# A change to a kernel

A Trainium2 kernel in Tile for eight cores. Each change is traced through the code before it is run; then its result is given, and at the end why.

## The inputs

From the reference program:

~~~python
kernel_name = 'mk_vit_tower_d1_tok_img256_r4_7624f6'
~~~

The reference program's inputs, by name, type and shape, before any split over the cores:

~~~text
x: bfloat16 [4, 64, 64, 64]
L0_tok_conv1_w: bfloat16 [16, 64]
L0_tok_conv1_b: bfloat16 [16]
L0_tok_bn_gamma: bfloat16 [16]
L0_tok_bn_beta: bfloat16 [16]
L0_tok_bn_mean: bfloat16 [16]
L0_tok_bn_var: bfloat16 [16]
L0_tok_conv2_w: bfloat16 [9, 16]
L0_tok_conv2_b: bfloat16 [9]
L0_attn_Wq: bfloat16 [64, 64]
L0_attn_bq: bfloat16 [64]
L0_attn_Wk: bfloat16 [64, 64]
L0_attn_bk: bfloat16 [64]
L0_attn_Wv: bfloat16 [64, 64]
L0_attn_bv: bfloat16 [64]
L0_attn_Wo: bfloat16 [64, 64]
L0_attn_bo: bfloat16 [64]
L0_ffn_gate_w: bfloat16 [64, 8]
L0_ffn_gate_b: bfloat16 [8]
L0_ffn_w1: bfloat16 [8, 64, 256]
L0_ffn_b1: bfloat16 [8, 256]
L0_ffn_w2: bfloat16 [8, 256, 64]
L0_ffn_b2: bfloat16 [8, 64]
~~~

## The kernel

This version passes the check below.

~~~python
import numpy as np
import ml_dtypes
import concourse.bass as bass
import concourse.tile as tile
from concourse import mybir
from concourse.libnrt import PhysicalAddress, logical_to_physical_core_id
from concourse.replica_groups import get_dma_mask_from_physical
F32 = mybir.dt.float32
BF = mybir.dt.bfloat16
AF = mybir.ActivationFunctionType
OP = mybir.AluOpType
AX = mybir.AxisListType
ET = mybir.EngineType
G = [list(range(8))]
BIG = 1.0e20
CAP = 2560
def input_shard_spec():
    return {"x": (("core_a", "core_b"), None, None, None)}
def _route(arm, r):
    me = arm.logical
    p = logical_to_physical_core_id(me - me % 8 + r, arm.node_id_4)
    q = PhysicalAddress.from_phys(p)
    return q.pnc, q.rid, get_dma_mask_from_physical(int(arm) % 128, p)
def _mask_between(arm, src, dst):
    base = arm.logical - arm.logical % 8
    a = logical_to_physical_core_id(base + src, arm.node_id_4)
    b = logical_to_physical_core_id(base + dst, arm.node_id_4)
    return get_dma_mask_from_physical(a, b)
def _consts():
    p = np.arange(128)
    ident = np.eye(128, dtype=np.float32)
    key = (p % 32) * 4 + p // 32
    lt = (key[:, None] < key[None, :]).astype(np.float32)
    bdiag = (p[:, None] // 32 == p[None, :] // 32).astype(np.float32)
    tie = np.zeros((128, 128), np.float32)
    tie[:, 0:8] = 8 - np.arange(8)[None, :]
    tie[0:8, 8:16] = np.eye(8)
    tie[0:8, 16:24] = -BIG * (1 - np.eye(8))
    tie[0, 32] = 1.0
    cen = np.eye(128, dtype=np.float32)
    cen[63, 0:64] -= 1.0
    cen[127, 64:128] -= 1.0
    sel = np.zeros((2, 64, 4, 2, 64), np.float32)
    for e in range(8):
        sel[:, e, e // 2, e % 2, :] = 1.0
    spread = np.zeros((128, 128), np.float32)
    for o in range(17):
        spread[o, o::32] = 1.0
    return np.concatenate([ident, bdiag, spread, tie, lt, cen, sel.reshape(128, 512)], axis=1).astype(ml_dtypes.bfloat16)
def kernel(tc, ins, outs):
    nc = tc.nc
    V, S, T, P = nc.vector, nc.scalar, nc.tensor, nc.gpsimd
    mm = T.matmul
    out = outs[0]
    cst_d = nc.inline_tensor(_consts(), name="cst_d")
    before = (np.arange(8)[None, :] < np.arange(8)[:, None]).astype(np.float32)
    bef_d = nc.inline_tensor(before.astype(ml_dtypes.bfloat16), name="bef_d")
    with (
        tc.sbuf_pool(name="sb", bufs=1) as sb,
        tc.sbuf_pool(name="wk", bufs=2) as wk,
        tc.psum_pool(name="ps", bufs=1) as ps,
    ):
        def t(shape, dt, name):
            return sb.tile(shape, dt, name=name)
        def psS():
            return ps.tile([128, 1024], F32, name="Sx", tag="S", bufs=2)
        def psH(shape=(128, 512), dt=F32):
            return ps.tile(list(shape), dt, name="Hx", tag="H", bufs=2)
        UY = ps.tile([128, 1024], F32, name="UY")
        region = tc.manual_schedule(engines={ET.PE, ET.Activation, ET.DVE, ET.Pool, ET.SP})
        region.__enter__()
        S.preload_act_table_set("natural_log_exp_and_others")
        xin = ins["x"]
        xc = t([64, 4, 2, 512], BF, "xc")
        xcv = xin[0].rearrange("c (q g r) w -> c q g (r w)", q=4, g=2)
        xo = t([128, 18, 64], BF, "xo")
        par = t([32, 14], BF, "par")
        w1T = t([64, 32], BF, "w1T")
        cst = t([128, 1280], BF, "cst")
        V.memset(w1T[:], 0.0)
        V.memset(par[:], 0.0)
        V.memset(par[:, 0:1], 1.0)
        V.memset(par[:, 4:5], 1.0)
        warm = t([128, 512], BF, "warm")
        V.memset(warm[:], 0.0)
        V.memset(xo[0:32, 0:1, :], 0.0)
        V.memset(xo[96:128, 17:18, :], 0.0)
        def col(v):
            return v[:].unsqueeze(1)
        nc.sync.dma_start(out=xc[:, :, 0, :], in_=xcv[:, :, 0, :])
        S.dma_start(out=w1T[:, 0:16], in_=ins["L0_tok_conv1_w"].rearrange("o c -> c o"))
        nc.sync.dma_start(out=xc[:, :, 1, :], in_=xcv[:, :, 1, :])
        S.dma_start(out=cst[:, 0:512], in_=cst_d[:, 0:512])
        for k, nm in enumerate(("bn_var", "bn_gamma", "bn_mean", "conv1_b", "bn_beta")):
            (P if k % 2 else S).dma_start(out=par[0:16, k:k + 1], in_=col(ins["L0_tok_" + nm]))
        S.dma_start(out=par[0:16, 5:14], in_=ins["L0_tok_conv2_w"].rearrange("k o -> o k"))
        P.dma_start(out=par[16:17, 5:14], in_=ins["L0_tok_conv2_b"][:].unsqueeze(0))
        pid = nc.sync.partition_id()
        chan = bass.ds((pid % 2) * 32, 32)
        for q in range(4):
            lo, hi = q * 16 - 1, q * 16 + 17
            a, b = max(lo, 0), min(hi, 64)
            nc.sync.dma_start(
                out=xo[q * 32:q * 32 + 32, a - lo:a - lo + b - a, :],
                in_=xin[0, chan, a:b, :])
        wqkv = t([64, 3, 64], BF, "wqkv")
        bqkv = t([64, 3, 1], BF, "bqkv")
        for k, nm in enumerate("qkv"):
            nc.sync.dma_start(out=wqkv[:, k, :], in_=ins["L0_attn_W" + nm][:, :])
            P.dma_start(out=bqkv[:, k, :], in_=col(ins["L0_attn_b" + nm]))
        wo = t([64, 64], BF, "wo")
        nc.sync.dma_start(out=wo[:], in_=ins["L0_attn_Wo"][:, :])
        bo_bc = t([128, 64], BF, "bo_bc")
        nc.sync.dma_start(out=bo_bc[:], in_=ins["L0_attn_bo"][:].unsqueeze(0).to_broadcast([128, 64]))
        ident = cst[:, 0:128]
        bdiag = cst[:, 128:256]
        tie = cst[:, 384:392]
        nc.sync.dma_start(out=cst[:, 512:1280], in_=cst_d[:, 512:1280])
        lt = cst[:, 512:640]
        cen = cst[:, 640:768]
        sel = cst[:, 768:1280].rearrange("p (k m) -> p k m", k=4)
        gw = t([128, 8], BF, "gw")
        for h in range(2):
            nc.sync.dma_start(out=gw[64 * h:64 * h + 64], in_=ins["L0_ffn_gate_w"][:, :])
        w1 = t([128, 4, 256], BF, "w1")
        w1s = t([128, 4, 256], BF, "w1s")
        w1v = ins["L0_ffn_w1"].rearrange("(k e) d f -> e d k f", e=2)
        b1v = ins["L0_ffn_b1"].rearrange("(k e) f -> e k f", e=2)
        for h in range(2):
            nc.sync.dma_start(out=w1[64 * h:64 * h + 64], in_=w1v[h])
        w2 = t([128, 2, 8, 64], BF, "w2")
        for c in range(2):
            nc.sync.dma_start(out=w2[:, c], in_=ins["L0_ffn_w2"][:, c * 128:c * 128 + 128, :].rearrange("e f d -> f e d"))
        b2p = t([128, 64], BF, "b2p")
        P.memset(b2p[:], 0.0)
        nc.sync.dma_start(out=b2p[0:8, :], in_=ins["L0_ffn_b2"][:, :])
        bef = t([128, 8], BF, "bef")
        nc.sync.dma_start(out=bef[:], in_=bef_d[bass.ds(pid, 1), :].to_broadcast([128, 8]))
        eps = t([128, 1], F32, "eps")
        V.memset(eps[:], 1e-5)
        Yt = t([128, 16, 66], BF, "Yt")
        V.memset(Yt[:, :, 0:1], 0.0)
        V.memset(Yt[:, :, 65:66], 0.0)
        ones = t([128, 128], BF, "ones")
        P.memset(ones[:], 1.0)
        nhalf = t([128, 16], F32, "nhalf")
        V.memset(nhalf[:], -0.5)
        e0 = t([64, 1], F32, "e0")
        xx = t([128, 2, 2, 512], BF, "xx")
        xkv = [xx[:, g, 0, :].rearrange("p (t w) -> p t w", w=64) for g in range(2)]
        for g in range(2):
            V.memset(xkv[g][:, :, 63:64], 1.0)
        wrm = psS()
        for k in range(16):
            mm(wrm[:, (k % 2) * 512:(k % 2) * 512 + 512], warm[:, 0:128], warm[:], start=True, stop=True)
        spf = t([32, 128], F32, "spf")
        V.tensor_copy(spf[:], cst[0:32, 256:384])
        lnp = t([32, 4], F32, "lnp")
        S.activation(lnp[:, 2:3], par[:, 0:1], AF.Ln, bias=eps[0:32])
        S.activation(lnp[:, 3:4], lnp[:, 2:3], AF.Exp, scale=-0.5)
        tb = t([32, 1], F32, "tb")
        V.tensor_sub(tb[:], par[:, 3:4], par[:, 2:3])
        V.tensor_mul(lnp[:, 0:1], lnp[:, 3:4], par[:, 1:2])
        V.scalar_tensor_tensor(lnp[:, 1:2], tb[:], lnp[:, 0:1], par[:, 4:5], op0=OP.mult, op1=OP.add)
        psb = psH()
        mm(psb[:, 0:2], spf[:], lnp[:, 0:2], start=True, stop=True)
        pc2 = psH()
        mm(pc2[:, 0:9], cst[0:32, 256:384], par[:, 5:14], start=True, stop=True)
        sbias = t([128, 2], F32, "sbias")
        V.tensor_copy(sbias[:], psb[:, 0:2])
        c2s = t([128, 9], F32, "c2s")
        V.tensor_copy(c2s[:], pc2[:, 0:9])
        stat = t([128, 9, 128], BF, "stat")
        pconv = psS()
        for g in range(2):
            for q in range(4):
                mm(pconv[q * 32:q * 32 + 32, g * 512:g * 512 + 512], w1T[:], xc[:, q, g, :],
                   start=True, stop=True, tile_position=(0, q * 32))
        for g in range(2):
            S.activation(Yt[:, g * 8:g * 8 + 8, 1:65],
                         pconv[:, g * 512:g * 512 + 512].rearrange("p (r w) -> p r w", w=64),
                         AF.Relu, bias=sbias[:, 1:2], scale=sbias[:, 0:1])
        for i in range(3):
            V.tensor_tensor(stat[:, 3 * i:3 * i + 3, :], c2s[:, 3 * i:3 * i + 3].unsqueeze(2).to_broadcast([128, 3, 128]),
                            bdiag.unsqueeze(1).to_broadcast([128, 3, 128]), op=OP.mult)
        V.tensor_copy(e0[:], cst[0:64, 0:1])
        hps = [UY[:, 0:512], UY[:, 512:1024]]
        hv = [hps[k].rearrange("p (t w) -> p t w", w=64) for k in range(2)]
        TAPS = ((0, 1), (2,), (3, 4), (5,), (6, 7), (8,))
        wds, prs = {}, {}
        def wd_mm(n):
            if n >= 12:
                return
            g, taps = n // 6, TAPS[n % 6]
            wds[n] = psS() if len(taps) == 2 else psH()
            for z, k in enumerate(taps):
                j = k % 3
                mm(wds[n][:, z * 512:z * 512 + 512], stat[:, k, :],
                   Yt[:, 8 * g:8 * g + 8, 2 - j:66 - j], start=True, stop=True)
        def xrow(g, k):
            i = k // 3
            return xo[:, i + 8 * g:i + 8 * g + 8, :].rearrange("p r w -> p (r w)")
        def inv_mul(n):
            g, m = n // 6, n % 6
            taps = TAPS[m]
            wd = wds.pop(n)
            pr = wk.tile([128, 2, 8, 64], BF, name="pr", bufs=6)
            prs[n] = pr
            prf = pr[:].rearrange("p z r w -> p z (r w)")
            if len(taps) == 1:
                V.tensor_tensor(prf[:, 0], xrow(g, taps[0]), wd[:], op=OP.mult)
                return
            wb = wk.tile([128, 2, 512], BF, name="wb", bufs=3)
            S.activation(wb[:].rearrange("p z f -> p (z f)"), wd[:], AF.Copy)
            if m == 2:
                P.tensor_tensor(prf[:, 0], xrow(g, taps[0]), wb[:, 0], op=OP.mult)
                V.tensor_tensor(prf[:, 1], xrow(g, taps[1]), wb[:, 1], op=OP.mult)
            else:
                V.tensor_tensor(prf, xrow(g, taps[0]).unsqueeze(1).to_broadcast([128, 2, 512]), wb[:], op=OP.mult)
            if m == 4:
                V.tensor_tensor(pr[:], pr[:], prs[n - 4][:], op=OP.add)
        def inv_acc(g, k, start=False, stop=False):
            j = k % 3
            m = [m for m in range(6) if k in TAPS[m]][0]
            pr = prs[6 * g + m][:, TAPS[m].index(k)]
            ho = hv[g]
            if j == 1:
                mm(ho, ident, pr, start=start, stop=stop, skip_group_check=True)
            elif j == 0:
                mm(ho[:, :, 1:64], ident, pr[:, :, 0:63], start=start, stop=stop, skip_group_check=True)
            else:
                mm(ho[:, :, 0:63], ident, pr[:, :, 1:64], start=start, stop=stop, skip_group_check=True)
        def inv_step(n):
            g, m = n // 6, n % 6
            inv_mul(n)
            wd_mm(n + 4)
            if m == 0 and g == 1:
                inv_acc(0, 8, stop=True)
            if m == 2:
                inv_acc(g, 2, start=True)
            if m == 3:
                inv_acc(g, 4)
            if m == 4:
                inv_acc(g, 5)
                inv_acc(g, 3)
            if m == 5:
                inv_acc(g, 6)
                inv_acc(g, 7)
                if g == 1:
                    inv_acc(1, 8, stop=True)
        h0b = t([128, 16, 64], F32, "h0b")
        hsb = t([128, 16, 64], F32, "hsb")
        xcq = t([128, 8, 64], F32, "xcq")
        lnt = {}
        def ln_stats(g):
            st = t([128, 8, 6], F32, f"st{g}")
            for k in range(8):
                V.bn_stats(st[:, k, :], hps[g][:, k * 64:k * 64 + 64])
            ms, d, va, rs, nm, lv = (t([128, 8], F32, f"{x}{g}") for x in ("ms", "dl", "va", "rs", "nm", "lv"))
            V.tensor_sub(d[:], st[:, :, 1], st[:, :, 4])
            V.tensor_add(va[:], st[:, :, 2], st[:, :, 5])
            V.scalar_tensor_tensor(d[:], d[:], 0.25, d[:], op0=OP.mult, op1=OP.mult)
            V.scalar_tensor_tensor(va[:], va[:], 1.0 / 64.0, d[:], op0=OP.mult, op1=OP.add)
            S.activation(lv[:], va[:], AF.Ln, bias=eps[:])
            S.activation(rs[:], lv[:], AF.Exp, scale=-0.5)
            V.tensor_add(ms[:], st[:, :, 1], st[:, :, 4])
            V.scalar_tensor_tensor(xcq[:, 4:8], ms[:, 4:8].unsqueeze(2).to_broadcast([128, 4, 64]), -0.5, hv[g][:, 4:8, :], op0=OP.mult, op1=OP.add)
            V.scalar_tensor_tensor(nm[:], ms[:], -0.5, rs[:], op0=OP.mult, op1=OP.mult)
            V.tensor_tensor(xkv[g][:, 4:8, 0:63], xcq[:, 4:8, 0:63], rs[:, 4:8].unsqueeze(2).to_broadcast([128, 4, 63]), op=OP.mult)
            for k in range(4):
                S.activation(xkv[g][:, k, 0:63], hv[g][:, k, 0:63], AF.Identity, bias=nm[:, k:k + 1], scale=rs[:, k:k + 1])
        def keep_h(g):
            S.activation(hsb[:, 8 * g:8 * g + 8, :], hv[g], AF.Copy)
            P.tensor_tensor(h0b[:, 8 * g:8 * g + 8, :], hsb[:, 8 * g:8 * g + 8, :], bo_bc[:].unsqueeze(1).to_broadcast([128, 8, 64]), op=OP.add)
        qT = t([128, 16, 128], BF, "qT")
        qTv = qT[:].rearrange("p (u h) k -> p h u k", h=2)
        xTv = [xx[:, g, 1, :].rearrange("p (u k) -> p u k", k=128) for g in range(2)]
        def turn(g):
            ptx = psH((128, 1024), BF)
            for u in range(4):
                T.transpose(ptx[:, u * 128:u * 128 + 128], xx[:, g, 0, u * 128:u * 128 + 128], ident)
            V.tensor_copy(xx[:, g, 1, :], ptx[:, 0:512])
        def query(g):
            for h in range(2):
                pq = psH()
                mm(pq[:], aT[64 * h:64 * h + 64, :], xTv[g][64 * h:64 * h + 64], start=True, stop=True)
                o, i = qTv[:, h, 4 * g:4 * g + 4, :], pq[:].rearrange("p (u k) -> p u k", k=128)
                if h:
                    S.activation(o, i, AF.Copy)
                else:
                    V.tensor_copy(o, i)
        xx2 = t([128, 2, 2, 512], BF, "xx2")
        def swap(g):
            with tc.collective(replica_groups=G, shared_outs=[xx2[:, g]], sems=1, stream=f"x{g}") as cc:
                for arm in tc.SwitchCoreId([ET.Pool]):
                    pnc, rid, msk = _route(arm, arm.logical % 8 ^ 1)
                    cc.remote_dma(xx2[:, g], xx[:, g], remote_sem=cc.sems[0], pid=pnc, routing_id=rid, dma_engine_mask=msk)
                cc.wait_inc(cc.sems[0], bin(msk).count("1"), acquire=[xx2[:, g]])
        def XK(s, q):
            return (xx, xx2)[s][:, q // 8, 0, (q % 8) * 64:(q % 8) * 64 + 64]
        def XT(s, u):
            return (xx, xx2)[s][:, u // 4, 1, (u % 4) * 128:(u % 4) * 128 + 128]
        wf = t([64, 3, 64], F32, "wf")
        wkm = t([64, 64], F32, "wkm")
        aT = t([128, 128], BF, "aT")
        wov = t([128, 65], BF, "wov")
        mq = t([128, 2], BF, "mq")
        def weights_qk():
            P.tensor_tensor(wf[:], wqkv[:], wqkv[:, :, 63:64].to_broadcast([64, 3, 64]), op=OP.subtract)
            P.tensor_copy(wkm[:], wf[:, 1, :])
            P.tensor_copy(wf[:, 0, 63:64], bqkv[:, 0, :])
            P.tensor_copy(wkm[:, 63:64], bqkv[:, 1, :])
            P.tensor_copy(wf[:, 2, 63:64], bqkv[:, 2, :])
            pw = hps[1]
            for h in range(2):
                for c in range(2):
                    mm(pw[64 * h:64 * h + 64, 64 * c:64 * c + 64], wf[:, 0, :], wf[:, 1, :], start=True, stop=True, tile_position=(0, 64 * h))
                mm(pw[64 * h:64 * h + 64, 192:193], wf[:, 0, :], e0[:], start=True, stop=True, tile_position=(0, 64 * h))
                mm(pw[64 * h:64 * h + 64, 193:194], wkm[:], e0[:], start=True, stop=True, tile_position=(0, 64 * h))
            V.tensor_scalar(aT[:], pw[:, 0:128], 0.125, None, op0=OP.mult)
            V.tensor_copy(mq[:], pw[:, 192:194])
        def weights_v():
            pwo = psH((128, 1024), BF)
            T.transpose(pwo[0:64, 0:64], wo[:], ident[0:64, 0:64])
            woT = t([64, 64], F32, "woT")
            V.tensor_copy(woT[:], pwo[0:64, 0:64])
            pv = psH()
            for h in range(2):
                mm(pv[64 * h:64 * h + 64, 0:64], wf[:, 2, :], woT[:], start=True, stop=True, tile_position=(0, 64 * h))
            V.tensor_copy(wov[:, 0:64], pv[:, 0:64])
            V.tensor_copy(wov[0:64, 64:65], cst[0:64, 63:64])
            V.tensor_copy(wov[64:128, 64:65], cst[64:128, 127:128])
        gws = t([128, 8], BF, "gws")
        def weights_ffn():
            for n in range(2):
                pf1 = psH()
                mm(pf1[:], cen, w1[:, 2 * n:2 * n + 2, :], start=True, stop=True)
                V.tensor_copy(w1s[:, 2 * n:2 * n + 2, :], pf1[:].rearrange("p (k f) -> p k f", k=2))
            for h in range(2):
                nc.sync.dma_start(out=w1s[64 * h + 63:64 * h + 64], in_=b1v[h:h + 1])
            pgw = psH()
            mm(pgw[:, 0:8], cen, gw[:], start=True, stop=True)
            V.tensor_copy(gws[0:64], pgw[0:64, 0:8])
            gwh = t([128, 8], BF, "gwh")
            V.tensor_copy(gwh[64:128], pgw[64:128, 0:8])
            V.tensor_tensor(gws[64:128], pgw[64:128, 0:8], gwh[64:128], op=OP.subtract)
            nc.sync.dma_start(out=gws[63:64], in_=ins["L0_ffn_gate_b"][:].unsqueeze(0))
        rmask = t([128, 16], F32, "rmask")
        def row_mask():
            pm = [psH(), psH()]
            for k in range(16):
                h = k % 2
                mm(pm[h][:, (k // 2) * 2:(k // 2) * 2 + 2], XT(0, k // 2)[64 * h:64 * h + 64], mq[64 * h:64 * h + 64, :], start=True, stop=True)
            msk2 = t([128, 16, 2], F32, "msk2")
            for h in range(2):
                V.tensor_scalar(msk2[:].rearrange("p (u h) c -> p h u c", h=2)[:, h],
                                pm[h][:, 0:16].rearrange("p (u c) -> p u c", c=2), 0.0, None, op0=OP.not_equal)
            V.tensor_mul(rmask[:], msk2[:, :, 0], msk2[:, :, 1])
        h1 = t([128, 16, 64], F32, "h1")
        ysc = t([128, 16, 64], F32, "ysc")
        oneh = t([128, 16, 2, 64], BF, "oneh")
        lm = t([128, 16, 8], F32, "lm")
        P.memset(oneh[:], 0.0)
        cum = t([128, 17, 8], F32, "cum")
        P.memset(cum[:, 0, :], 0.0)
        allc = t([128, 8, 8], BF, "allc")
        cnt = t([128, 8], BF, "cnt")
        gate = t([128, 16], F32, "gate")
        def send_counts():
            V.tensor_copy(cnt[:], cum[:, 16, :])
            with tc.collective(replica_groups=G, shared_outs=[allc[:]], sems=1, stream="y") as cc:
                inc = cc.remote_dma_broadcast_einops(allc[:], cnt[:], remote_sem=cc.sems[0], repeat="R p f -> S p R f")
                cc.wait_inc(cc.sems[0], inc, acquire=[allc[:]])
        def keep():
            ex = t([128, 16, 8], F32, "ex")
            S.activation(ex[:], lm[:], AF.Exp)
            sm = t([128, 16], F32, "sm")
            sc = t([128, 16], F32, "sc")
            V.tensor_reduce(sm[:], ex[:], axis=AX.X, op=OP.add)
            V.reciprocal(sc[:], sm[:])
            offs = t([128, 8, 8], BF, "offs")
            V.tensor_tensor(offs[:], allc[:], bef[:].unsqueeze(2).to_broadcast([128, 8, 8]), op=OP.mult)
            pp = psH()
            mm(pp[:, 0:8], lt, cnt[:], start=True, stop=False)
            for r in range(8):
                mm(pp[:, 0:8], ones[:], offs[:, r, :], start=False, stop=(r == 7))
            kp = t([128, 16, 8], F32, "kp")
            V.tensor_tensor(kp[:], cum[:, 1:17, :], pp[:, 0:8].unsqueeze(1).to_broadcast([128, 16, 8]), op=OP.add)
            V.scalar_tensor_tensor(kp[:], kp[:], float(CAP), oneh[:, :, 0, 0:8], op0=OP.is_le, op1=OP.mult)
            V.tensor_reduce(gate[:], kp[:], axis=AX.X, op=OP.add)
            V.tensor_mul(gate[:], gate[:], sc[:])
        blocks = [(0, 2), (2, 4), (6, 4), (10, 4), (14, 2)]
        steps = []
        for b, (t0, nt) in enumerate(blocks):
            kt = 8 // nt
            grp = []
            for s in range(2):
                for u in range(0, 8, kt // 2):
                    grp.append([(s, h, u + k) for k in range(kt // 2) for h in range(2)])
            for n, keys in enumerate(grp):
                steps.append((b, n, len(grp), keys))
        NS = len(steps)
        sts, pts = {}, {}
        UYv = UY[:].rearrange("p (r c) -> p r c", r=2)
        def qk_ops(g):
            b, n, N, keys = steps[g]
            t0, nt = blocks[b]
            w = nt * 128
            st = psS()
            sts[g] = st
            def pair(k2):
                for c in range(2):
                    for h in range(2):
                        s, hh, u = keys[2 * k2 + h]
                        kk = h * (len(keys) // 2) + k2
                        mm(st[64 * c:64 * c + 64, kk * w:kk * w + w], XT(s, u)[64 * h:64 * h + 64, 64 * c:64 * c + 64],
                           qT[64 * h:64 * h + 64, t0:t0 + nt, :], start=True, stop=True, tile_position=(64 * h, 64 * c))
            for k2 in range(len(keys) // 2):
                pair(k2)
        def emit_exp(g):
            pt = wk.tile([128, 1024], BF, name="pt", bufs=6)
            S.activation(pt[:], sts.pop(g)[:], AF.Exp)
            pts[g] = pt
        def emit_pv(g):
            b, n, N, keys = steps[g]
            t0, nt = blocks[b]
            w = nt * 128
            pt = pts.pop(g)
            nk = len(keys)
            for k2 in range(nk // 2):
                for c in range(2):
                    s, h, u = keys[2 * k2 + c]
                    kk = c * (nk // 2) + k2
                    for r in range(2):
                        mm(UYv[64 * c:64 * c + 64, r, 0:w], XK(s, 2 * u + h)[64 * r:64 * r + 64],
                           pt[64 * r:64 * r + 64, kk * w:kk * w + w],
                           start=(n == 0 and k2 == 0), stop=(n == N - 1 and k2 == nk // 2 - 1),
                           tile_position=(64 * r, 64 * c), skip_group_check=True)
        x2b = [t([128, 4, 2, 64], BF, f"x2b{k}") for k in range(2)]
        for o in x2b:
            P.memset(o[:, :, :, 63:64], 1.0)
        clk = {"now": 0.0, "dve": 0.0, "act": 0.0, "pe": 0.0}
        def dv(cost, after=0.0):
            clk["dve"] = max(clk["dve"], clk["now"], after) + cost
            return clk["dve"]
        def pe(cost):
            clk["pe"] = max(clk["pe"], clk["now"]) + cost
            return clk["pe"] + 0.1
        def evac(o, i, cols, fast):
            if fast:
                S.activation(o, i, AF.Copy)
                return clk["pe"] + 0.25 + cols / 1200
            V.tensor_copy(o, i)
            return dv(0.065 + cols / 960, clk["pe"] + 0.1)
        tail = []
        def EE():
            return V if tail else P
        def chain(b):
            t0, nt = blocks[b]
            tl = slice(t0, t0 + nt)
            nn = slice(0, nt)
            N = nt * 128
            uc = wk.tile([128, 2, N], BF, name="uc", tag="uc")
            if tail:
                S.activation(uc[:, 0], UYv[:, 0, 0:N], AF.Copy)
                V.tensor_copy(uc[:, 1], UYv[:, 1, 0:N])
                dv(0.07 + N / 960)
            else:
                V.tensor_copy(uc[:], UYv[:, :, 0:N])
                dv(0.07 + 2 * N / 960, clk["pe"] + 0.1)
            yield clk["dve"] + 0.1, 0.3
            pa = psH()
            pav = pa[:, 0:nt * 65].rearrange("p (t w) -> p t w", w=65)
            for k in range(nt):
                for r in range(2):
                    mm(pav[:, k, :], uc[:, r, k * 128:k * 128 + 128], wov[:], start=(r == 0), stop=(r == 1))
            pe(0.05 + nt * 0.07)
            rz = wk.tile([128, 4], F32, name="rz")
            V.reciprocal(rz[:, nn], pav[:, :, 64])
            V.tensor_mul(rz[:, nn], rz[:, nn], rmask[:, tl])
            V.tensor_tensor(h1[:, tl, :], pav[:, :, 0:64], rz[:, nn].unsqueeze(2).to_broadcast([128, nt, 64]), op=OP.mult)
            V.tensor_tensor(h1[:, tl, :], h1[:, tl, :], h0b[:, tl, :], op=OP.add)
            st = wk.tile([128, 4, 6], F32, name="stb")
            for k in range(nt):
                V.bn_stats(st[:, k, :], h1[:, t0 + k, :])
            mean = wk.tile([128, 4], F32, name="meanb")
            var = wk.tile([128, 4], F32, name="varb")
            d = wk.tile([128, 4], F32, name="db")
            rs = wk.tile([128, 4], F32, name="rsb")
            xc = wk.tile([128, 4, 64], F32, name="xcen")
            EE().tensor_tensor(d[:, nn], st[:, nn, 1], st[:, nn, 4], op=OP.subtract)
            EE().tensor_tensor(var[:, nn], st[:, nn, 2], st[:, nn, 5], op=OP.add)
            EE().tensor_tensor(d[:, nn], d[:, nn], d[:, nn], op=OP.mult)
            EE().tensor_scalar(d[:, nn], d[:, nn], 0.25, 1e-5, op0=OP.mult, op1=OP.add)
            EE().tensor_scalar(var[:, nn], var[:, nn], 1.0 / 64.0, None, op0=OP.mult)
            EE().tensor_tensor(var[:, nn], var[:, nn], d[:, nn], op=OP.add)
            if tail:
                lnv = wk.tile([128, 4], F32, name="lnv")
                S.activation(lnv[:, nn], var[:, nn], AF.Ln)
                S.activation(rs[:, nn], lnv[:, nn], AF.Exp, scale=-0.5)
            else:
                P.tensor_tensor(rs[:, nn], var[:, nn], nhalf[:, nn], op=OP.pow)
            V.tensor_tensor(mean[:, nn], st[:, nn, 1], st[:, nn, 4], op=OP.add)
            V.scalar_tensor_tensor(xc[:, nn], mean[:, nn].unsqueeze(2).to_broadcast([128, nt, 64]), -0.5, h1[:, tl, :], op0=OP.mult, op1=OP.add)
            x2 = x2b[b % 2]
            EE().tensor_tensor(x2[:, nn, 0, 0:63], xc[:, nn, 0:63], rs[:, nn].unsqueeze(2).to_broadcast([128, nt, 63]), op=OP.mult)
            EE().tensor_copy(x2[:, nn, 1, 0:63], x2[:, nn, 0, 0:63])
            dv(0.35 + nt * 0.33, clk["pe"] + 0.1)
            yield clk["dve"] + (0.5 if tail else 2.0 + nt * 0.2), 0.3
            pt = psH((128, 1024), BF)
            for k in range(nt):
                T.transpose(pt[:, k * 128:k * 128 + 128], x2[:, k].rearrange("p a w -> p (a w)"), ident)
            pe(0.05 + nt * 0.07)
            x2T = wk.tile([128, 512], BF, name="x2T", bufs=3)
            yield evac(x2T[:, 0:N], pt[:, 0:N], N, tail) + 0.1, 0.15
            while b > 0 and b - 1 not in gated:
                yield clk["now"] + 0.1, 0.2
            gated.add(b)
            pg = psH()
            pgv = pg[:, 0:nt * 8].rearrange("p (t e) -> p t e", e=8)
            for k in range(nt):
                mm(pgv[:, k, :], x2T[:, k * 128:k * 128 + 128], gws[:], start=True, stop=True)
            pe(nt * 0.04)
            mx = wk.tile([128, 4], F32, name="mx")
            V.tensor_reduce(mx[:, nn], pgv, axis=AX.X, op=OP.max)
            V.tensor_tensor(lm[:, tl], pgv, mx[:, nn].unsqueeze(2).to_broadcast([128, nt, 8]), op=OP.subtract)
            eq = wk.tile([128, 4, 8], F32, name="eq")
            V.scalar_tensor_tensor(eq[:, nn], lm[:, tl], 0.0, tie.unsqueeze(1).to_broadcast([128, nt, 8]), op0=OP.is_equal, op1=OP.mult)
            V.tensor_reduce(mx[:, nn], eq[:, nn], axis=AX.X, op=OP.max)
            V.tensor_tensor(oneh[:, tl, 0, 0:8], eq[:, nn], mx[:, nn].unsqueeze(2).to_broadcast([128, nt, 8]), op=OP.is_equal)
            EE().tensor_copy(oneh[:, tl, 1, 0:8], oneh[:, tl, 0, 0:8])
            dv(0.5 + nt * 0.02, clk["pe"] + 0.1)
            for k in range(t0, t0 + nt):
                EE().tensor_tensor(cum[:, k + 1, :], cum[:, k, :], oneh[:, k, 0, 0:8], op=OP.add)
            if b == len(blocks) - 1:
                send_counts()
            yield clk["dve"] + 0.1, 0.3
            pt = psH((128, 1024), BF)
            for k in range(nt):
                T.transpose(pt[:, k * 128:k * 128 + 128], oneh[:, t0 + k].rearrange("p a w -> p (a w)"), ident)
            pe(0.05 + nt * 0.07)
            ohT = wk.tile([128, 512], BF, name="ohT", bufs=3)
            yield evac(ohT[:, 0:N], pt[:, 0:N], N, tail) + 0.1, 0.25, 2
            xm = wk.tile([128, 4, 512], BF, name="xm", bufs=3)
            for k2 in range(2):
                oh = [psH(), psH()]
                for c in range(2):
                    for h in range(2):
                        mm(oh[h][64 * c:64 * c + 64, 0:N], sel[64 * h:64 * h + 64, 2 * k2 + h, 64 * c:64 * c + 64], ohT[64 * h:64 * h + 64, 0:N],
                           start=True, stop=True, tile_position=(64 * h, 64 * c))
                pe(N / 1950)
                for h in range(2):
                    V.tensor_tensor(xm[:, 2 * k2 + h, 0:N], x2T[:, 0:N], oh[h][:, 0:N], op=OP.mult)
                    dv(0.065 + N / 960, clk["pe"] + 0.1)
                yield clk["dve"] - (0.5 if k2 == 0 else 0.0), 0.27 if k2 == 0 else N / 975, 2 if k2 == 0 else 1
            hs = wk.tile([128, 2, 512], BF, name="hs", bufs=3)
            for f in range(2):
                ph = psH()
                for k in range(4):
                    mm(ph[:, 0:N], w1s[:, k, f * 128:f * 128 + 128], xm[:, k, 0:N], start=(k == 0), stop=(k == 3))
                    if k == 1:
                        pe(N / 975)
                        hold.add(b)
                        yield clk["now"], N / 975
                        hold.discard(b)
                pe(N / 975)
                if tail:
                    S.activation(hs[:, f, 0:N], ph[:, 0:N], AF.Relu)
                else:
                    V.tensor_scalar(hs[:, f, 0:N], ph[:, 0:N], 0.0, None, op0=OP.max)
                    dv(0.065 + N / 960, clk["pe"] + 0.1)
                yield clk["now"] if f == 0 else clk["dve"] + 0.1, N / 975 if f == 0 else 0.53
            ym = wk.tile([128, 4, 8, 64], BF, name="ym", bufs=3)
            for q in range(nt):
                py = psH()
                for f in range(2):
                    mm(py[:], hs[:, f, q * 128:q * 128 + 128], w2[:, f], start=(f == 0), stop=(f == 1))
                pe(0.53)
                V.tensor_tensor(ym[:, q], py[:].rearrange("p (e d) -> p e d", e=8), oneh[:, t0 + q, 0, 0:8].unsqueeze(2).to_broadcast([128, 8, 64]), op=OP.mult)
                dv(0.6, clk["pe"] + 0.1)
                EE().tensor_tensor(ym[:, q, 0:4], ym[:, q, 0:4], ym[:, q, 4:8], op=OP.add)
                EE().tensor_tensor(ym[:, q, 0:2], ym[:, q, 0:2], ym[:, q, 2:4], op=OP.add)
                EE().tensor_tensor(ym[:, q, 0], ym[:, q, 0], ym[:, q, 1], op=OP.add)
                if q < nt - 1:
                    yield clk["dve"] - 0.65, 0.53
            yield clk["dve"] + (0.2 if tail else 0.9), 0.15
            pb = psH()
            for q in range(nt):
                mm(pb[:, q * 64:q * 64 + 64], ohT[:, q * 128:q * 128 + 128], b2p[:], start=True, stop=True)
            pe(0.15)
            V.tensor_tensor(ysc[:, tl, :], ym[:, nn, 0, :], pb[:, 0:nt * 64].rearrange("p (t w) -> p t w", w=64), op=OP.add)
            dv(0.065 + nt * 0.067)
        chains = []
        gated = set()
        hold = set()
        def pump(lead, budget, switch):
            on = False
            for c in sorted(chains, key=lambda c: (c[0] in gated, c[0])):
                while True:
                    if hold - {c[0]} and c[4] > 1:
                        break
                    extra = 0.0 if on else switch
                    if c[2] > clk["now"] + lead or max(clk["pe"], clk["now"]) + c[3] + extra > clk["now"] + budget:
                        break
                    clk["pe"] = max(clk["pe"], clk["now"]) + extra
                    on = on or c[3] > 0
                    try:
                        r = next(c[1])
                        c[2], c[3], c[4] = r[0], r[1], r[2] if len(r) > 2 else 1
                    except StopIteration:
                        chains.remove(c)
                        break
        def start(b):
            gen = chain(b)
            r = next(gen)
            chains.append([b, gen, r[0], r[1], 1])
        STEP = 0.93
        first1 = min(g for g in range(NS) if steps[g][3][0][2] >= 4)
        first1 = min(g for g in range(NS) if steps[g][3][0][2] >= 4)
        for n in range(4):
            wd_mm(n)
        for n in range(7):
            inv_step(n)
            if n == 3:
                weights_qk()
        ln_stats(0)
        inv_step(7)
        inv_step(8)
        inv_step(9)
        turn(0)
        query(0)
        inv_step(10)
        qk_ops(0)
        emit_exp(0)
        inv_step(11)
        qk_ops(1)
        emit_exp(1)
        ln_stats(1)
        for g in range(2, first1):
            qk_ops(g)
            emit_exp(g)
        turn(1)
        query(1)
        keep_h(0)
        keep_h(1)
        weights_v()
        row_mask()
        if True:
            held = []
            for g in range(NS):
                b, n, N, keys = steps[g]
                clk["now"] = g * STEP
                if g + 1 < NS:
                    if g + 1 >= first1:
                        qk_ops(g + 1)
                        emit_exp(g + 1)
                    pe(0.3)
                if g == first1 - 1:
                    swap(0)
                    swap(1)
                if g == first1 + 1:
                    weights_ffn()
                if g > 0:
                    held.append(g - 1)
                if not (b > 0 and 1 <= n <= 2) and g >= first1:
                    for p in held:
                        emit_pv(p)
                        pe(0.27)
                    held = []
                if n == 0 and b > 0:
                    start(b - 1)
                pump(0.6, 1.5, 0.22)
            emit_pv(NS - 1)
            clk["now"] = NS * STEP
            pe(0.2)
            tail.append(1)
            start(len(blocks) - 1)
            while chains:
                pump(0.0, 0.8, 0.1)
                clk["now"] += 0.1
        region.__exit__(None, None, None)
        ob = t([128, 16, 64], BF, "ob")
        keep()
        V.tensor_tensor(ysc[:], ysc[:], gate[:].unsqueeze(2).to_broadcast([128, 16, 64]), op=OP.mult)
        V.tensor_tensor(ob[:], ysc[:], h1[:], op=OP.add)
        every = t([128, 8, 1024], BF, "every")
        obf = ob[:].rearrange("p t w -> p (t w)")
        with tc.collective(replica_groups=G, shared_outs=[every[:]], sems=1, stream="z") as cc:
            for arm in tc.SwitchCoreId([ET.Pool]):
                r = arm.logical % 8
                if r:
                    pnc, rid, msk = _route(arm, 0)
                    cc.remote_dma(every[:, r, :], obf, remote_sem=cc.sems[0], pid=pnc, routing_id=rid, dma_engine_mask=msk)
                else:
                    cc.wait_entry_barrier(synchronizes=[every[:]])
                    cc.wait_inc(cc.sems[0], sum(bin(_mask_between(arm, k, 0)).count("1") for k in range(1, 8)), acquire=[every[:]])
        ov = out.rearrange("b (h c q r) w -> q c (b h) (r w)", h=2, c=32, q=4)
        with tc.If(nc.partition_id() == 0):
            for r in range(8):
                eng = nc.sync if r % 2 else nc.scalar
                eng.dma_start(out=ov[:, :, r], in_=every[:, r, :] if r else obf)
~~~

## The check

Each version is built for the chip and then run in the instruction-level simulator with its race detector on. The run must end, and the outputs must be finite and agree with the reference within bounds. A version can fail by a data race, a semaphore race, a deadlock, NaN or inf, wrong values, a read of memory that it has not written, or a refusal by the build. The simulator fills memory that was never written with NaN and refuses most reads of bytes that still belong to an earlier tile. Tile gives a tile its slot at its first write; tiles of one tag take their slots in the order in which the code first writes them, while other ready work may be reordered; a deadlock over slots is found when the kernel is built.

## Change 1, to the kernel above

~~~diff
--- before.py
+++ after.py
@@ -7,6 +7,7 @@
 from concourse.replica_groups import get_dma_mask_from_physical
 F32 = mybir.dt.float32
 BF = mybir.dt.bfloat16
+I32 = mybir.dt.int32
 AF = mybir.ActivationFunctionType
 OP = mybir.AluOpType
 AX = mybir.AxisListType
@@ -14,6 +15,7 @@
 G = [list(range(8))]
 BIG = 1.0e20
 CAP = 2560
+LIMIT = 1.0
 def input_shard_spec():
     return {"x": (("core_a", "core_b"), None, None, None)}
 def _route(arm, r):
@@ -330,6 +332,60 @@
             V.tensor_copy(wov[:, 0:64], pv[:, 0:64])
             V.tensor_copy(wov[0:64, 64:65], cst[0:64, 63:64])
             V.tensor_copy(wov[64:128, 64:65], cst[64:128, 127:128])
+        safe = t([1, 2], I32, "safe")
+        def bound():
+            mean = t([64, 2], F32, "bmean")
+            V.tensor_reduce(mean[:], wqkv[:, 0:2, :], axis=AX.X, op=OP.add)
+            V.tensor_scalar(mean[:], mean[:], 1.0 / 64.0, None, op0=OP.mult)
+            wc = t([64, 2, 65], F32, "wc")
+            P.tensor_tensor(wc[:, :, 0:64], wqkv[:, 0:2, :], mean[:].unsqueeze(2).to_broadcast([64, 2, 64]), op=OP.subtract)
+            P.tensor_copy(wc[:, 0, 64:65], bqkv[:, 0, :])
+            pb = psH()
+            mm(pb[0:64, 0:65], wc[:, 1, 0:64], wc[:, 0, :], start=True, stop=True)
+            mc = t([64, 65], F32, "mc")
+            S.activation(mc[:], pb[0:64, 0:65], AF.Copy, scale=0.125)
+            pg = psH()
+            mm(pg[0:65, 0:65], mc[:], mc[:], start=True, stop=True)
+            junk = t([65, 65], F32, "junk")
+            S.activation(junk[:], pg[0:65, 0:65], AF.Square)
+            two = t([65, 2], F32, "two")
+            V.tensor_reduce(two[:, 0:1], junk[:, 0:64], axis=AX.X, op=OP.add)
+            V.tensor_copy(two[64:65, 0:1], pg[64:65, 64:65])
+            wt = t([65, 2], F32, "wt")
+            P.memset(wt[:], 1.0 / 0.52)
+            P.memset(wt[:, 1:2], 0.0)
+            P.memset(wt[64:65, 0:1], 0.0)
+            P.memset(wt[64:65, 1:2], 1.0 / 4.0)
+            pf = psH()
+            mm(pf[0:1, 0:2], two[:, 0:1], wt[:], start=True, stop=True)
+            le = t([1, 2], F32, "le")
+            V.tensor_scalar(le[:], pf[0:1, 0:2], LIMIT, None, op0=OP.is_le)
+            V.tensor_tensor(safe[:, 0:1], le[:, 0:1], le[:, 1:2], op=OP.mult)
+        def exact_max(upto):
+            rm = t([128, 16, 4], F32, "rm")
+            nm = t([128, 16], F32, "nmax")
+            mt = t([128, 16, 128], BF, "mt")
+            V.memset(mt[:], 0.0)
+            for k in range(16):
+                for s in range(2):
+                    for g in range(2):
+                        st = psS()
+                        for h in range(2):
+                            mm(st[:, h * 512:h * 512 + 512], qT[64 * h:64 * h + 64, k, :], (xx, xx2)[s][64 * h:64 * h + 64, g, 1, :], start=True, stop=True)
+                        V.tensor_reduce(rm[:, k, 2 * s + g:2 * s + g + 1], st[:], axis=AX.X, op=OP.max)
+            V.tensor_reduce(nm[:], rm[:], axis=AX.X, op=OP.max)
+            for c in (63, 127):
+                V.tensor_scalar(mt[:, :, c], nm[:], -1.0, None, op0=OP.mult)
+            for k in range(2):
+                st = psS()
+                for u in range(8):
+                    mm(st[:, u * 128:u * 128 + 128], mt[:, 8 * k + u, :], ident, start=True, stop=True)
+                V.tensor_tensor(qT[:, 8 * k:8 * k + 8, :], qT[:, 8 * k:8 * k + 8, :], st[:].rearrange("p (u k) -> p u k", k=128), op=OP.add)
+            for g in range(upto):
+                qk_ops(g)
+                emit_exp(g, pts.get(g))
+                if g not in pts_open:
+                    emit_pv(g)
         gws = t([128, 8], BF, "gws")
         def weights_ffn():
             for n in range(2):
@@ -359,7 +415,6 @@
         h1 = t([128, 16, 64], F32, "h1")
         ysc = t([128, 16, 64], F32, "ysc")
         oneh = t([128, 16, 2, 64], BF, "oneh")
-        lm = t([128, 16, 8], F32, "lm")
         P.memset(oneh[:], 0.0)
         cum = t([128, 17, 8], F32, "cum")
         P.memset(cum[:, 0, :], 0.0)
@@ -372,12 +427,6 @@
                 inc = cc.remote_dma_broadcast_einops(allc[:], cnt[:], remote_sem=cc.sems[0], repeat="R p f -> S p R f")
                 cc.wait_inc(cc.sems[0], inc, acquire=[allc[:]])
         def keep():
-            ex = t([128, 16, 8], F32, "ex")
-            S.activation(ex[:], lm[:], AF.Exp)
-            sm = t([128, 16], F32, "sm")
-            sc = t([128, 16], F32, "sc")
-            V.tensor_reduce(sm[:], ex[:], axis=AX.X, op=OP.add)
-            V.reciprocal(sc[:], sm[:])
             offs = t([128, 8, 8], BF, "offs")
             V.tensor_tensor(offs[:], allc[:], bef[:].unsqueeze(2).to_broadcast([128, 8, 8]), op=OP.mult)
             pp = psH()
@@ -388,7 +437,6 @@
             V.tensor_tensor(kp[:], cum[:, 1:17, :], pp[:, 0:8].unsqueeze(1).to_broadcast([128, 16, 8]), op=OP.add)
             V.scalar_tensor_tensor(kp[:], kp[:], float(CAP), oneh[:, :, 0, 0:8], op0=OP.is_le, op1=OP.mult)
             V.tensor_reduce(gate[:], kp[:], axis=AX.X, op=OP.add)
-            V.tensor_mul(gate[:], gate[:], sc[:])
         blocks = [(0, 2), (2, 4), (6, 4), (10, 4), (14, 2)]
         steps = []
         for b, (t0, nt) in enumerate(blocks):
@@ -417,8 +465,8 @@
                            qT[64 * h:64 * h + 64, t0:t0 + nt, :], start=True, stop=True, tile_position=(64 * h, 64 * c))
             for k2 in range(len(keys) // 2):
                 pair(k2)
-        def emit_exp(g):
-            pt = wk.tile([128, 1024], BF, name="pt", bufs=6)
+        def emit_exp(g, pt=None):
+            pt = pt or wk.tile([128, 1024], BF, name="pt", bufs=6)
             S.activation(pt[:], sts.pop(g)[:], AF.Exp)
             pts[g] = pt
         def emit_pv(g):
@@ -523,15 +571,18 @@
             pe(nt * 0.04)
             mx = wk.tile([128, 4], F32, name="mx")
             V.tensor_reduce(mx[:, nn], pgv, axis=AX.X, op=OP.max)
-            V.tensor_tensor(lm[:, tl], pgv, mx[:, nn].unsqueeze(2).to_broadcast([128, nt, 8]), op=OP.subtract)
+            lm = wk.tile([128, 4, 8], F32, name="lm")
+            V.tensor_tensor(lm[:, nn], pgv, mx[:, nn].unsqueeze(2).to_broadcast([128, nt, 8]), op=OP.subtract)
             eq = wk.tile([128, 4, 8], F32, name="eq")
-            V.scalar_tensor_tensor(eq[:, nn], lm[:, tl], 0.0, tie.unsqueeze(1).to_broadcast([128, nt, 8]), op0=OP.is_equal, op1=OP.mult)
+            V.scalar_tensor_tensor(eq[:, nn], lm[:, nn], 0.0, tie.unsqueeze(1).to_broadcast([128, nt, 8]), op0=OP.is_equal, op1=OP.mult)
             V.tensor_reduce(mx[:, nn], eq[:, nn], axis=AX.X, op=OP.max)
             V.tensor_tensor(oneh[:, tl, 0, 0:8], eq[:, nn], mx[:, nn].unsqueeze(2).to_broadcast([128, nt, 8]), op=OP.is_equal)
             EE().tensor_copy(oneh[:, tl, 1, 0:8], oneh[:, tl, 0, 0:8])
             dv(0.5 + nt * 0.02, clk["pe"] + 0.1)
             for k in range(t0, t0 + nt):
                 EE().tensor_tensor(cum[:, k + 1, :], cum[:, k, :], oneh[:, k, 0, 0:8], op=OP.add)
+            ex = wk.tile([128, 4, 8], F32, name="ex")
+            S.activation(ex[:, nn], lm[:, nn], AF.Exp)
             if b == len(blocks) - 1:
                 send_counts()
             yield clk["dve"] + 0.1, 0.3
@@ -588,8 +639,22 @@
             for q in range(nt):
                 mm(pb[:, q * 64:q * 64 + 64], ohT[:, q * 128:q * 128 + 128], b2p[:], start=True, stop=True)
             pe(0.15)
-            V.tensor_tensor(ysc[:, tl, :], ym[:, nn, 0, :], pb[:, 0:nt * 64].rearrange("p (t w) -> p t w", w=64), op=OP.add)
-            dv(0.065 + nt * 0.067)
+            prb = wk.tile([128, 4], F32, name="prb")
+            V.tensor_reduce(prb[:, nn], ex[:, nn], axis=AX.X, op=OP.add)
+            V.reciprocal(prb[:, nn], prb[:, nn])
+            zt = wk.tile([128, 4, 64], F32, name="zt")
+            z, sub = zt[:, nn], ysc[:, tl, :]
+            V.tensor_tensor(z, ym[:, nn, 0, :], pb[:, 0:nt * 64].rearrange("p (t w) -> p t w", w=64), op=OP.add)
+            V.tensor_tensor(z, z, prb[:, nn].unsqueeze(2).to_broadcast([128, nt, 64]), op=OP.mult)
+            good = wk.tile([128, 4, 64], I32, name="good")
+            neg = wk.tile([128, 4, 64], F32, name="neg")
+            EE().tensor_scalar(good[:, nn], z, 0.0, 0.0, op0=OP.mult, op1=OP.is_equal)
+            EE().tensor_scalar(sub, z, 0.0, 1e4, op0=OP.is_gt, op1=OP.mult)
+            EE().tensor_scalar(neg[:, nn], z, 0.0, 1e4, op0=OP.is_lt, op1=OP.mult)
+            EE().tensor_tensor(sub, sub, neg[:, nn], op=OP.subtract)
+            yield clk["dve"] + (0.2 if tail else 2.0), 0.0
+            V.copy_predicated(sub, good[:, nn], z)
+            dv(0.2 + nt * 0.2)
         chains = []
         gated = set()
         hold = set()
@@ -615,6 +680,7 @@
             r = next(gen)
             chains.append([b, gen, r[0], r[1], 1])
         STEP = 0.93
+        guard = min(g for g in range(NS) if steps[g][3][0][0] == 1)
         first1 = min(g for g in range(NS) if steps[g][3][0][2] >= 4)
         first1 = min(g for g in range(NS) if steps[g][3][0][2] >= 4)
         for n in range(4):
@@ -651,6 +717,11 @@
                 b, n, N, keys = steps[g]
                 clk["now"] = g * STEP
                 if g + 1 < NS:
+                    if g + 1 == guard:
+                        flag = nc.values_load(safe[0:1, 0:1], engines=[ET.PE, ET.Activation, ET.DVE], min_val=0, max_val=1)
+                        pts_open = set(pts)
+                        with tc.If(flag == 0):
+                            exact_max(g + 1)
                     if g + 1 >= first1:
                         qk_ops(g + 1)
                         emit_exp(g + 1)
@@ -660,6 +731,8 @@
                     swap(1)
                 if g == first1 + 1:
                     weights_ffn()
+                if g == first1:
+                    bound()
                 if g > 0:
                     held.append(g - 1)
                 if not (b > 0 and 1 <= n <= 2) and g >= first1:
~~~

### Trace

1. The hunks in order.
- `I32` and `LIMIT` are added.
- `safe`, `bound()` and `exact_max()` are added: single-buffer `t` tiles, PSUM tags H and S, and rewrites of `qT`, `pts` and UY.
- The full-size `lm` is dropped, and the softmax sum leaves `keep()`.
- `emit_exp` takes an optional tile.
- In `chain`, `lm` and `ex` become `wk` tiles (`bufs=2`).
- The chain's end gains `prb`, `zt`, `good`, `neg`, one more yield and `copy_predicated`.
- `guard`, `values_load`, a `tc.If` and a call of `bound()` at `g == first1` are added.

2. Step indices. Blocks with nt=2 have kt=4, so each s gives u=0,2,4,6 and 8 steps in all; nt=4 gives 16. The totals are 8+16+16+16+8 = 64. `first1`=2 and `guard`=4. `bound()` is written at g=2, and the load of `safe[0:1, 0:1]` at g=3. `safe[:, 0:1]` is written by the last line of `bound()`; column 1 is neither written nor read. Closed.

3. `bound()` operands. `wc[:, 1, 64]` is never written; is it read? The matmul takes `wc[:, 1, 0:64]` and `wc[:, 0, :]`, and column 64 of row 0 comes from `bqkv`. `two[:, 0:1]` is filled on 65 partitions and then overwritten at partition 64. `wt` has both columns filled. Pool touches only SBUF (`wc`, `wt`), and every PSUM read is on ScalarE or VectorE, which the Trainium skill's PSUM page allows. Each output is at most 65 fp32, inside one bank. Closed.

4. Pool order. `wc` on Pool comes after the swaps' waits at g=1. Could those waits need `bound()`? A swap sends `xx`, complete after `turn(1)`, and each send precedes its own wait. There is no cycle.

5. `exact_max(4)`. At g=3, steps 0 and 1 have had `emit_pv` (held at g=2), so `pts_open` is {2,3}. In the branch, steps 0 and 1 get new `pt` tiles and are accumulated again, with `start=(n == 0 and k2 == 0)` restarting the sums. Steps 2 and 3 overwrite their own tiles. `mt` columns 63 and 127 become rows that meet the key's constant 1.0 at channel 63, so a maximum is subtracted in both copies. The branch uses PE, ScalarE and VectorE, the three engines given the flag. Closed.

6. Arithmetic. `gate` was keep times 1/sum(exp); now `z` carries `prb`, and `gate` is keep alone. For finite `z`, `good` is 1 and `copy_predicated(sub, good, z)` writes `z`. The product is the same.

7. Lifetime of the new `ex`. It is first written by `S.activation(ex[:, nn], lm[:, nn], AF.Exp)` in the gating stage and last read by `V.tensor_reduce(prb[:, nn], ex[:, nn], ...)` in the final matmul stage. `ohT` has nearly the same life (written one stage later, read by the `pb` matmul) and has `bufs=3`; `ex` has two slots. So `ex` of chain b+2 needs chain b's `prb` reduction. Does that reduction come earlier in the written order? Chains 0..3 start at g=8, 24, 40, 56, and chain 4 after the loop.

8. The pump by hand for chain 1, times from g=24, k counting steps and `STEP`=0.93. Each step charges PE 0.3+0.27, leaving 0.36 for chains, of which 0.22 goes on a switch.
- The `pa` stage runs at k=2 and sets ready = dve+2.8, about 7.28; transposes at k=8; gate at k=10; one-hot transposes at k=12; first `sel` stage at k=14, second at k=16.
- Each of the four `w1s` halves costs 0.525+0.22 = 0.745, about two spare steps: k=20, 23, 27, 29.
- `w2` stages follow at about k=31, 33, 38 and 39.
The loop ends at k=40, so chain 1 is barely short of its final stage when the tail begins.

9. Chain 2 in the same run. It starts at k=16; `pa` at k=18, transposes at k=24, gate at k=26, so `ex`(2) is taken there. After that, gated chains sort by b, chain 1 goes first, and the budget blocks chain 2 except for the one-hot transposes near k=34. At the tail chain 2 still owes both `sel` stages, all four `w1s` halves, four `w2` stages and the `pb` stage.

10. Tail clock, now=37.2. Remaining PE charges for chain 2 are about 0.53+2.1+2.1+0.15 = 4.9, plus the dve+0.2 wait, so its `prb` cannot be emitted before about 42.5. Chain 4 is ungated and sorts first: `pa` near 38.9, then transposes, evacuation and gate. Chain 3 gates near 39.1, so the `b - 1 not in gated` wait does not delay it. `ex`(4) is therefore likely written before the line that frees `ex`(2). A small clock error does not reverse this, since chain 2 is a whole `w1s`/`w2` phase behind.

11. `ex`(3) against `prb`(1): chain 3's gate is near 39.1 and chain 1's final stage is ready near 39.27. This pair is close; with little between the two lines it might be only a stall. It does not decide.

12. Does the wait of step 10 close a cycle, or only stall? `ex`(4) sits on ScalarE, which the `tc.manual_schedule` region lists, so if the written order is kept everything after it on ScalarE waits. In the tail `evac(..., tail)` puts chain 4's `ohT` on ScalarE just after `ex`(4), and `S.activation(hs[:, f, 0:N], ...)` puts remaining Relus there too. Chain 2's last Relu and `w2` work, or chain 4's `sel` matmuls through `ohT`, lie between. VectorE's `xm` and `ym` multiplies on those results are written before `prb`(2), on an engine the region also lists. So `prb`(2) waits for `xm`/`ym`, these for PE, PE for ScalarE, ScalarE for `ex`(4)'s slot, and the slot for `prb`(2). That is a cycle.

13. Could `prb`(2) be moved earlier, since it depends only on `ex`(2)? The region is `tc.manual_schedule` over PE, Activation, DVE, Pool and SP, which names the engines to be kept in written order. How strictly the builder does so is not in the printed lines; this is the main doubt.

14. Other new `wk` tiles. `lm` and `eq` die within their stage. `zt`, `good` and `neg` live across one yield at the chain's end, and chains two apart do not cross there. `prb` and `zt` are first written in the last stage. Closed.

15. Weighing. Values, flag and branch trace clean. The one fault is two slots for `ex` while up to four chains are open in the tail; it is fixed by the written order, not by timing on the chip. The forecast is a slot deadlock, found at build.

Verdict before the run: it deadlocks (chance of passing: 20 in 100).

### Result

The version deadlocked.

~~~text
concourse.bass_interp.DeadlockException: Deadlock detected!
Tile ex_3158 (needed by I-3159, InstActivation from kernel.py::585) is waiting for a slot of tag 'ex' (without tag= or offset=, a tile's tag is its name) of pool 'wk' (bufs=2); all of that tag's slots are held by ex_2533, ex_2804.
Tile Hx_3179 (needed by I-3180, InstMatmult from kernel.py::591) is waiting for a slot of tag 'H' of pool 'ps' (bufs=2); all of that tag's slots are held by Hx_3161, Hx_3171.
If the tiles on a line above must be live at the same time, raise bufs= for their tag or give some of them another tag.
Core 0, ins I-3175, InstActivation from kernel.py::499 deadlocked waiting for instruction I-3159, InstActivation from kernel.py::585 to start in instruction I-3175
Core 0, ins I-3178, InstActivation from kernel.py::619 deadlocked waiting for instruction I-3175, InstActivation from kernel.py::499 to start in instruction I-3178
Core 0, ins I-3181, InstMatmult from kernel.py::591 deadlocked waiting for instruction I-3180, InstMatmult from kernel.py::591 to start in instruction I-3181
Core 0, ins I-3182, InstMatmult from kernel.py::591 deadlocked waiting for instruction I-3180, InstMatmult from kernel.py::591 to start in instruction I-3182
Core 0, ins I-3185, InstActivation from kernel.py::499 deadlocked waiting for instruction I-3182, InstMatmult from kernel.py::591 to complete in instruction I-3185
Core 0, ins I-3185, InstActivation from kernel.py::499 deadlocked waiting for instruction I-3181, InstMatmult 
~~~

## Trying a fix

Step 7 names the fault: `ex_2533` and `ex_2804` hold both slots when `ex_3158` (I-3159) asks. Three waiting one-hot transposes, I-3180 to I-3182, suggest a four-tile chain, so likely step 11's pair rather than step 10's. Five chains need five slots; three would still tie chain 4 to chain 1.

~~~diff
--- before.py
+++ after.py
@@ -582,5 +582,5 @@
             for k in range(t0, t0 + nt):
                 EE().tensor_tensor(cum[:, k + 1, :], cum[:, k, :], oneh[:, k, 0, 0:8], op=OP.add)
-            ex = wk.tile([128, 4, 8], F32, name="ex")
+            ex = wk.tile([128, 4, 8], F32, name="ex", bufs=5)
             S.activation(ex[:, nn], lm[:, nn], AF.Exp)
             if b == len(blocks) - 1:
~~~

Five chains each take one `ex`, so none waits for an earlier `prb` reduction, whatever the pump's order. Three more slots of 32 fp32 add 384 bytes per partition, less than the dropped full-size `lm` and `ex` took. `H` was full only behind the stalled ScalarE queue and should drain. `zt` and `good` cross one short yield with chains in order. A fault in the flag, the branch or the predicated copy could still lie hidden. Chance of passing: 82 in 100.

The patched version passed the check.

The run confirms that five slots remove the `ex` wait and that nothing else fails the check; the patched version was not run on a chip. It cures the fault and adds no order, giving up 384 bytes per partition. "Five chains need five slots" is too strong: five rule out reuse, while fewer might do where an earlier chain's reduction is already written. Which chains held the slots was read from ids and stays likely. `prb` still has the default two slots, though no wait on it showed.

## Why change 1 failed

A tile waits until a slot of its tag is free. With `bufs=2`, the `ex` of chain b+2 can be written only after the `prb` reduction of chain b, which the manual schedule may place behind work that itself waits for that write. Here `Hx_3179` waits for an `H` slot, and the readers of both held slots, I-3175 and I-3178, stand behind I-3159 on ScalarE. Before the change `lm` and `ex` did not rotate: they were single full-size tiles, and the softmax sum ran once in `keep()`, after all chains.

On a chip. The build stops while the instructions are being ordered, so no program exists and nothing reaches a chip.

The trace in hindsight. Step 7 decided it: two `ex` slots, held until the final reduction. The pair chosen is likely wrong. Step 11, "It does not decide", is likely false by the ids: chain 3's `ex` against chain 1 is the blocked wait. Steps 10 and 12 blamed `ex`(4) against `prb`(2), which is likely not reached. Step 8's "`w2` stages follow at about k=31, 33, 38 and 39" is likely off too: the seven ids 3164 to 3170 fit one `py` stage (tile, two matmuls, four elementwise operations), written after `ex_3158`. Step 14's "`zt`, `good` and `neg` live across one yield" is false for `neg`, last read by `EE().tensor_tensor(sub, sub, neg[:, nn], op=OP.subtract)` before the yield. Step 4 reads the swaps' `cc.wait_inc` as waits on Pool; by default it executes nothing and holds no engine, while later accesses to the acquired buffer wait, so its "no cycle" stands for another reason. Step 13 rested on unprinted builder behaviour; the result bears out the kept order, since ScalarE instructions waited on one another's start.

To carry over. When a full-size buffer becomes a rotating tile in interleaved generators, count the generators open between its first write and its last read, and compare that with `bufs` for every pair of generators `bufs` apart, including the close ones.
